# A change to a kernel

A Trainium2 kernel in raw Bass. Each change is traced through the code before it is run; then its result is given, and at the end why.

## The inputs

The reference program's inputs, by name, type and shape:

~~~text
L0_attn_x: float32 [8, 512, 256]
L0_attn_norm_w: float32 [256]
L0_attn_norm_b: float32 [256]
L0_attn_in_w: float32 [256, 1024]
L0_attn_in_b: float32 [1024]
L0_attn_conv_w: float32 [512, 4]
L0_attn_conv_b: float32 [512]
L0_attn_bc_w: float32 [512, 32]
L0_attn_bc_b: float32 [32]
L0_attn_dtr_w: float32 [512, 16]
L0_attn_dtr_b: float32 [16]
L0_attn_dt_w: float32 [16, 512]
L0_attn_dt_b: float32 [512]
L0_attn_out_w: float32 [512, 256]
L0_attn_out_b: float32 [256]
L0_ffn_wqkv: float32 [2, 256, 1536]
L0_ffn_q_scale: float32 [2, 64]
L0_ffn_k_scale: float32 [2, 64]
L0_ffn_wo: float32 [2, 512, 256]
L0_ffn_ln_g: float32 [2, 256]
L0_ffn_ln_b: float32 [2, 256]
L0_ffn_w1: float32 [2, 256, 1364]
L0_ffn_b1: float32 [2, 1364]
L0_ffn_w2: float32 [2, 682, 256]
L0_ffn_b2: float32 [2, 256]
L1_attn_Wq: float32 [256, 1024]
L1_attn_Wk: float32 [256, 1024]
L1_attn_Wv: float32 [256, 1024]
L1_attn_Wf: float32 [256, 1024]
L1_attn_Wb: float32 [256, 16]
L1_attn_A_log: float32 [16]
L1_attn_dt_bias: float32 [1024]
L1_attn_Wg: float32 [256, 1024]
L1_attn_bg: float32 [1024]
L1_attn_Wo: float32 [1024, 256]
L1_attn_norm_w: float32 [64]
L1_ffn_W1: float32 [1024, 256]
L1_ffn_W2: float32 [256, 1024]
L1_ffn_ln_g: float32 [256]
L1_ffn_ln_b: float32 [256]
L1_ffn_router_W: float32 [128, 256]
L1_ffn_router_b: float32 [128]
L1_ffn_raw_U: float32 [128, 256]
L1_ffn_raw_V: float32 [128, 256]
L1_ffn_gamma: float32 [1, 1, 256]
~~~

## The kernel

This version passes the check below. Parts that the changes do not touch are left out, as marked.

~~~python
from contextlib import ExitStack
import numpy as np
import concourse.bass as bass
from concourse import mybir
F32 = mybir.dt.float32
ACT = mybir.ActivationFunctionType
ALU = mybir.AluOpType
AX = mybir.AxisListType.X
P = 128
B, L, H = 8, 512, 256
NT = L // P
HC = H // P
LN_EPS = 1e-5
INNER, NS, CONV, DTR = 512, 16, 4, 16
IC = INNER // P
DEPTH, NH, DH, WIN = 2, 8, 64, 128
FI = NH * DH
FC = FI // P
HID = int(H * 4 * 2 / 3)
UC = -(-HID // P)
LAST = HID - (UC - 1) * P
QK_SCALE = 8.0
LH, LD = 16, 64
KD = LH * LD
KC = KD // P
NB, FF, TOPK, TAU, UNIT_EPS = 128, 1024, 8, 10.0, 1e-6
FFC = FF // P
# ... lines 28 to 44 left out
    after = (i[None, :] > i[:, None]).astype(np.float32)
# ... lines 46 to 51 left out
CONST_AT = {}
# ... lines 53 to 58 left out
    def __init__(self, products, banks, filled, emptied):
        self.banks, self.filled_sem, self.emptied_sem = banks, filled, emptied
        self.place, self.by, self.nth, count = {}, [], [], {}
        for i, (key, engine) in enumerate(products):
            assert key not in self.place, key
            self.place[key] = i
            count[engine] = count.get(engine, 0) + 1
            self.by.append(engine)
            self.nth.append(count[engine])
    def bank(self, key):
        return self.banks[self.place[key] % len(self.banks)]
    def claim(self, pe, key):
        before = self.place[key] - len(self.banks)
        if before >= 0:
            pe.wait_ge(self.emptied_sem[self.by[before]], self.nth[before])
        return self.bank(key)
    def filled(self, eng, key):
        eng.wait_ge(self.filled_sem, self.place[key] + 1)
        return self.bank(key)
    def emptied(self, eng, key):
        i = self.place[key]
        eng.wait_ge(self.emptied_sem[self.by[i]], self.nth[i])
class Chain:
    def __init__(self, eng, sem):
        self.eng, self.sem, self.count = eng, sem, 0
    def __call__(self, instruction):
        self.count += 1
        instruction.then_inc(self.sem, 1)
        self.eng.wait_ge(self.sem, self.count)
def split3(ap, n):
    return ap.rearrange("p (a b) -> p a b", a=n)
def spread(column, shape):
    return column.unsqueeze(2).to_broadcast(shape)
def end_of_turn(eng, arrived, go):
    eng.drain().then_inc(arrived, 1)
    eng.wait_ge(go, 1)
    eng.sem_clear(go)
ATT = [(l, t) for l in range(DEPTH) for t in range(NT)]
PAIRS = FC
STEPS = [(n, c) for n in range(NS) for c in range(IC)]
SEGMENTS = {}
# ... lines 100 to 105 left out
def chunks(segment, place, places=4):
    first, n = SEGMENTS.get(segment, (0, 0))
    per = -(-n // places)
    skip = places - -(-n // per) if n else places
    if place < skip:
        return range(0)
    at = (place - skip) * per
    return range(first + at, first + min(n, at + per))
def segment_rows(segment):
    first, n = SEGMENTS.get(segment, (0, 0))
    return range(first * 2 // IC, (first + n) * 2 // IC)
def score_heads(p):
    return [4 * (p // 2) + 2 * i + p % 2 for i in range(2)]
def block_products():
    out = []
    for l in range(DEPTH):
        out += [(("hT", l, c), "act") for c in range(HC)]
        for t in range(NT):
            out += [(("q", l, t), "dve"), (("k", l, t), "dve"), (("v", l, t), "act"),
                    (("qT", l, t), "act"), (("kT", l, t), "act")]
            out += [(("s", l, t, p), "dve") for p in range(PAIRS)]
            out += [(("pT", l, t, p), "act") for p in range(PAIRS)]
            out += [(("o", l, t), "dve"), (("oT", l, t), "act"), (("wo", l, t), "dve")]
        out += [(("nT", l, c), "act") for c in range(HC)]
        for f in range(UC):
            out += [(("gate", l, f), "act"), (("up", l, f), "dve")]
        out += [(("down", l, t), "dve") for t in range(NT)]
    return out
def ssm_products():
    out = [(("zT", c), "act") for c in range(HC)]
    out += [(("xb", f), "act") for f in range(IC)]
    out += [(("B",), "act"), (("C",), "act"), (("R",), "act")]
    out += [(("dt", c), "dve") for c in range(IC)] + [(("mean",), "dve")]
    for n in range(NS):
        out += [(("Brow", n), "act"), (("Crow", n), "dve")]
    out += [(("z", f), "act") for f in range(IC)] + [(("ssm", t), "dve") for t in range(NT)]
    return out
def stage_one(nc, w, mid, consts):
    with ExitStack() as ctx:
        def sb(name, shape, dt=F32):
            return ctx.enter_context(nc.sbuf_tensor("one_" + name, shape, dt))
        turn_sems = []
        def sem(name, per_turn=True):
            s = ctx.enter_context(nc.semaphore("one_" + name))
            if per_turn:
                turn_sems.append(s)
            return s
        ps = ctx.enter_context(nc.psum_tensor("one_ps", [P, 8, 512], F32))
        ident = sb("ident", [P, P])[:]
# ... lines 155 to 161 left out
        ones = sb("ones", [1, P])
# ... lines 163 to 167 left out
        cols, at = {}, 0
# ... lines 169 to 193 left out
        scratch = sb("scratch", [P, 2, L])
# ... lines 195 to 203 left out
        nmax = sb("nmax", [P, 2, 2])
        rsum = sb("rsum", [P, 2, NH])
        rinv = sb("rinv", [P, NH])
        zT = sb("zT", [P, HC, L])
        xb = sb("xb", [P, IC, L + CONV - 1])
        y = sb("y", [P, IC, L])
        xa = sb("xa", [P, IC, L])
        dt = sb("dt", [P, IC, L])
        bcr = sb("bcr", [NS, 3, L])
        brow = sb("brow", [P, 2, L])
        decay = sb("decay", [P, 4, L])
        st = sb("st", [P, 4, L])
        wload = sem("wload", False)
        setup = sem("setup", False)
        arrived = sem("arrived")
        go = {e: sem("go_" + e, False) for e in ("pe", "act", "dve", "pool")}
        FB = Banks(block_products(), [ps[:, i, :] for i in range(4)], sem("blk_filled"),
                   {"act": sem("blk_act_emptied"), "dve": sem("blk_dve_emptied")})
        MB = Banks(ssm_products(), [ps[:, 4 + i, :] for i in range(4)], sem("ssm_filled"),
                   {"act": sem("ssm_act_emptied"), "dve": sem("ssm_dve_emptied")})
        x_loaded = sem("x_loaded")
        stored = sem("stored")
        shifted = sem("shifted")
        x_again = sem("x_again")
# ... lines 228 to 238 left out
        p_ready = sem("p_ready")
        n_ready = sem("n_ready")
        out_ready = sem("out_ready")
        conv_ready = sem("conv_ready")
        xa_ready = sem("xa_ready")
        pre_ready = sem("pre_ready")
        e_ready = sem("e_ready")
        sp_ready = sem("sp_ready")
        dt_ready = sem("dt_ready")
        decay_ready = sem("decay_ready")
        bx_ready = sem("bx_ready")
        scanned = sem("scanned")
        hc_ready = sem("hc_ready")
        y_added = sem("y_added")
        zs_ready = sem("zs_ready")
        gated_ready = sem("gated_ready")
        def const(name):
            a, n = CONST_AT[name]
            return consts[:, a:a + n]
        weight_loads = [
            (ident, const("ident")), (window[:], const("window")), (rope_table, const("rope")), (in_w[:], w["L0_attn_in_w"].rearrange("(c p) n -> p c n", p=P)),
            (out_w[:], w["L0_attn_out_w"].rearrange("(c p) n -> p c n", p=P)),
            (bc_w[:], w["L0_attn_bc_w"].rearrange("(c p) n -> p c n", p=P)),
# ... lines 262 to 318 left out
        def _(pe):
            def mm(out, lhsT, rhs, first, last):
                return pe.matmul(out, lhsT, rhs, start=first, stop=last)
            def close(product, banks):
                product.then_inc(banks.filled_sem, 1)
            def turn(banks, key, source, n):
                bank = banks.claim(pe, key)
                for i in range(n):
                    last = pe.transpose(bank[:, i * P:(i + 1) * P], source(i), ident)
                close(last, banks)
            def ssm_inputs():
                pe.wait_ge(zn_ready, NT)
                for c in range(HC):
                    turn(MB, ("zT", c), lambda t: xs[:, t, c * P:(c + 1) * P], NT)
                ssm_project("xb", 0)
            def ssm_project(name, first_chunk):
                MB.emptied(pe, ("zT", HC - 1))
                for f in range(IC):
                    bank = MB.claim(pe, (name, f))
                    at = (first_chunk + f) * P
                    for c in range(HC):
                        last = mm(bank, in_w[:, c, at:at + P], zT[:, c, :], c == 0, c == HC - 1)
                    close(last, MB)
            def ssm_rates():
# ... lines 343 to 349 left out
                for c in range(IC):
                    bank = MB.claim(pe, ("dt", c))
                    close(mm(bank, dt_w[:, c * P:(c + 1) * P], bcr[:, 2, :], True, True), MB)
                bank = MB.claim(pe, ("mean",))
                pe.wait_ge(dt_ready, IC)
                for c in range(IC):
                    last = mm(bank[0:NS, :], mean_w[:], dt[:, c, :], c == 0, c == IC - 1)
                close(last, MB)
            def ssm_row(n):
                if n == 0:
                    MB.emptied(pe, ("mean",))
                pick = ident[0:NS, n:n + 1].to_broadcast([NS, P])
                for i, name in enumerate(("Brow", "Crow")):
                    bank = MB.claim(pe, (name, n))
                    close(mm(bank, pick, bcr[:, i, :], True, True), MB)
            def features(l):
                if l == 0:
                    pe.wait_ge(xn_ready, NT)
                else:
                    FB.emptied(pe, ("down", l - 1, NT - 1))
                for c in range(HC):
                    turn(FB, ("hT", l, c), lambda t: xf[:, t, c * P:(c + 1) * P], NT)
            def project(l, t):
                FB.emptied(pe, ("hT", l, HC - 1))
                for i, name in enumerate("qkv"):
                    bank = FB.claim(pe, (name, l, t))
                    for c in range(HC):
                        last = mm(bank, hT[:, c, t * P:(t + 1) * P], wqkv[:, l, c, i * FI:(i + 1) * FI],
                                  c == 0, c == HC - 1)
                    close(last, FB)
            def turn_qk(l, t):
                g = l * NT + t
                for i, name in enumerate(("qT", "kT")):
                    pe.wait_ge(qk_ready, 2 * g + i + 1)
                    turn(FB, (name, l, t), lambda p: qk[:, i, p * P:(p + 1) * P], PAIRS)
            def scores(l, t):
                g = l * NT + t
                FB.emptied(pe, ("kT", l, t))
                for p in range(PAIRS):
                    bank = split3(FB.claim(pe, ("s", l, t, p)), 2)
                    for h, head in enumerate(score_heads(p)):
                        rows = slice(head % 2 * DH, (head % 2 + 1) * DH)
                        for k in range(0 if t else 1, 2):
                            last = mm(bank[:, h, k * P:(k + 1) * P], qT[rows, head // 2, :],
                                      kT[rows, (g + k - 1) % 2, head // 2, :], True, True)
                    close(last, FB)
            def turn_p(l, t):
                g = l * NT + t
                for p in range(PAIRS):
                    bank = FB.claim(pe, ("pT", l, t, p)).rearrange("p (h k q) -> p h k q", h=2, k=2)
                    pe.wait_ge(p_ready, g * PAIRS + p + 1)
                    for h in range(2):
                        for k in range(0 if t else 1, 2):
                            last = pe.transpose(bank[:, h, k, :], sm[:, p % 2, h, k * P:(k + 1) * P], ident)
                    close(last, FB)
            def attend(l, t):
                g = l * NT + t
                bank = FB.claim(pe, ("o", l, t))
                FB.emptied(pe, ("pT", l, t, PAIRS - 1))
                for h in range(NH):
                    for k in range(0 if t else 1, 2):
                        last = mm(bank[:, h * DH:(h + 1) * DH], pT[:, h, k, :],
                                  vv[:, (g + k - 1) % 2, h * DH:(h + 1) * DH], k == 0 or t == 0, k == 1)
                close(last, FB)
            def attend_out(l, t):
                FB.emptied(pe, ("o", l, t))
                turn(FB, ("oT", l, t), lambda c: orow[:, c * P:(c + 1) * P], FC)
                bank = FB.claim(pe, ("wo", l, t))
                FB.emptied(pe, ("oT", l, t))
                for c in range(FC):
                    last = mm(bank[:, 0:H], oT[:, c, :], wo[:, l, c, :], c == 0, c == FC - 1)
                close(last, FB)
            def ffn_in(l):
                pe.wait_ge(n_ready, (l + 1) * NT)
                for c in range(HC):
                    turn(FB, ("nT", l, c), lambda t: xs[:, t, c * P:(c + 1) * P], NT)
            def ffn_hidden(l, f):
                if f == 0:
                    FB.emptied(pe, ("nT", l, HC - 1))
                m = P if f < UC - 1 else LAST
                for name, at in (("gate", HID), ("up", 0)):
                    bank = FB.claim(pe, (name, l, f))
                    for c in range(HC):
                        last = mm(bank[0:m, :], w1[:, l, c, at + f * P:at + f * P + m], hT[:, c, c:c + L],
                                  c == 0, c == HC - 1)
                    close(last, FB)
            def ffn_down(l):
                FB.emptied(pe, ("up", l, UC - 1))
                for t in range(NT):
                    bank = FB.claim(pe, ("down", l, t))
                    for f in range(UC):
                        m = P if f < UC - 1 else LAST + 1
                        last = mm(bank[:, 0:H], u[0:m, f, t * P:(t + 1) * P], w2[0:m, l, f, :],
                                  f == 0, f == UC - 1)
                    close(last, FB)
            def ssm_out():
                pe.wait_ge(gated_ready, IC)
                for t in range(NT):
                    bank = MB.claim(pe, ("ssm", t))[:, 0:H]
                    for c in range(IC):
                        mm(bank, y[:, c, t * P:(t + 1) * P], out_w[:, c, :], c == 0, False)
                    close(mm(bank, ones[:], out_b[:], False, True), MB)
# ... lines 452 to 485 left out
        def _(act):
            def run(out, src, func, **kw):
                return nc.scalar.activation(out, src, func, **kw)
            def ssm_prepare():
# ... lines 490 to 501 left out
                for c in range(IC):
                    MB.emptied(act, ("dt", c))
                    run(dt[:, c, :], dt[:, c, :], ACT.Exp).then_inc(e_ready, 1)
                for c in range(IC):
                    act.wait_ge(e_ready, c + 1)
                    run(dt[:, c, :], dt[:, c, :], ACT.Ln, bias=one[:]).then_inc(sp_ready, 1)
            def take_rows(segment):
                for n in segment_rows(segment):
                    src = MB.filled(act, ("Brow", n))
                    if n >= 2:
                        act.wait_ge(bx_ready, IC * (n - 1))
                    run(brow[:, n % 2, :], src, ACT.Copy).then_inc(MB.emptied_sem["act"], 1)
            def decays(chunk_range):
                for j in chunk_range:
                    for i in (2 * j, 2 * j + 1):
                        n, c = STEPS[i]
                        if i == 0:
                            act.wait_ge(dt_ready, IC)
                        if i >= 4:
                            act.wait_ge(scanned, i - 3)
                        run(decay[:, i % 4, :], dt[:, c, :], ACT.Exp, scale=-(n + 1.0)).then_inc(decay_ready, 1)
            def features(l):
                for c in range(HC):
                    run(hT[:, c, c:c + L], FB.filled(act, ("hT", l, c)), ACT.Copy)\
                        .then_inc(FB.emptied_sem["act"], 1)
            def squares(l, t):
                g = l * NT + t
                for i, name in enumerate("qk"):
                    bank = FB.filled(act, (name, l, t))
                    if 2 * g + i >= 1:
                        act.wait_ge(ssq_ready, 2 * g + i)
                    run(sq, bank, ACT.Square).then_inc(sq_ready, 1)
                bank = FB.filled(act, ("v", l, t))
                run(vv[:, g % 2, :], bank, ACT.Copy).then_inc(FB.emptied_sem["act"], 1)
# ... lines 536 to 541 left out
                def exps(p):
                    act.wait_ge(smax_ready, g * PAIRS + p + 1)
                    for h, head in enumerate(score_heads(p)):
                        s = sm[:, p % 2, h, lo:2 * P]
                        last = run(s, s, ACT.Exp, bias=nmax[:, p % 2, h:h + 1],
                                   accum_out=rsum[:, g % 2, head:head + 1])
                    last.then_inc(p_ready, 1)
                def take(p):
                    src = FB.filled(act, ("pT", l, t, p)).rearrange("p (h k q) -> p h k q", h=2, k=2)
                    k = 0 if t else 1
                    first, last = score_heads(p)
                    run(pT[:, first:last + 1:2, k:2, :], src[:, :, k:2, :], ACT.Copy)\
                        .then_inc(FB.emptied_sem["act"], 1)
# ... lines 555 to 611 left out
        def _(dve):
            chain = Chain(dve, dve_chain)
            norms = [0]
            def tt(out, a, b, op):
                return nc.vector.tensor_tensor(out, a, b, op)
            def norm(src, dst, signal):
# ... lines 618 to 622 left out
                chain(last)
                nc.vector.tensor_scalar(var[:], mv[:, :, 1], LN_EPS, None, ALU.add).then_inc(var_ready, 1)
                norms[0] += 1
                dve.wait_ge(rstd_ready, norms[0])
                for t in range(NT):
                    nc.vector.tensor_scalar(dst[:, t, :], src[:, t, :], mv[:, t, 0:1], rstd[:, t:t + 1],
                                            ALU.subtract, ALU.mult).then_inc(signal, 1)
            def ssm_prepare():
                for k in range(CONV):
# ... lines 632 to 642 left out
                for c in range(IC):
                    nc.vector.tensor_scalar(dt[:, c, :], MB.filled(dve, ("dt", c)), cols["dt_b"][:, c:c + 1],
                                            20.0, ALU.add, ALU.min).then_inc(MB.emptied_sem["dve"], 1)
                for c in range(IC):
                    dve.wait_ge(sp_ready, c + 1)
                    nc.vector.tensor_scalar(dt[:, c, :], dt[:, c, :], 0.001, 0.1, ALU.max, ALU.min)\
                        .then_inc(dt_ready, 1)
                MB.emptied(dve, ("B",))
                tt(bcr[:, 0, :], bcr[:, 0, :], MB.filled(dve, ("mean",))[0:NS, :], ALU.mult)\
                    .then_inc(MB.emptied_sem["dve"], 1)
            def scans(chunk_range):
                for j in chunk_range:
                    pair = (2 * j, 2 * j + 1)
                    for i in pair:
                        dve.wait_ge(decay_ready, i + 1)
                        dve.wait_ge(bx_ready, i + 1)
                        s = st[:, i % 4, :]
                        nc.vector.tensor_tensor_scan(s, decay[:, i % 4, :], s, 0.0, ALU.mult, ALU.add)\
                            .then_inc(scanned, 1)
                    for i in pair:
                        n, c = STEPS[i]
                        crow = MB.filled(dve, ("Crow", n))
                        dve.wait_ge(scanned, i + 1)
                        dst = y[:, c, :] if n == 0 else st[:, i % 4, :]
                        ins = tt(dst, st[:, i % 4, :], crow, ALU.mult)
                        ins.then_inc(MB.emptied_sem["dve"] if c == IC - 1 else hc_ready, 1)
            def rotate(l, t):
                g = l * NT + t
# ... lines 671 to 687 left out
                for i in range(2):
                    rows = qk[:, i, :].rearrange("p (h d) -> p h d", h=NH)
                    dve.wait_ge(rnorm_ready, 2 * g + i + 1)
                    tt(rows, rows, spread(rnorm[:, i, :], [P, NH, DH]), ALU.mult).then_inc(qk_ready, 1)
            def attention(l, t):
                g = l * NT + t
                lo = 0 if t else P
                scans(chunks((l, t), 0))
                for p in range(PAIRS):
# ... lines 697 to 702 left out
                    tt(s, bank[:, :, lo:2 * P], window[:, lo:2 * P].unsqueeze(1)
                       .to_broadcast([P, 2, 2 * P - lo]), ALU.add).then_inc(FB.emptied_sem["dve"], 1)
                    FB.emptied(dve, ("s", l, t, p))
                    nc.vector.tensor_reduce(nmax[:, p % 2, :], s, AX, ALU.max, negate=True).then_inc(smax_ready, 1)
                    if p % 2:
                        scans(chunks((l, t), 1 + p // 2))
# ... lines 709 to 717 left out
            def add_rows(key, t):
                tt(xf[:, t, :], xf[:, t, :], FB.filled(dve, key)[:, 0:H], ALU.add)\
                    .then_inc(FB.emptied_sem["dve"], 1)
            def ffn(l):
# ... lines 722 to 724 left out
                for f in range(UC):
# ... lines 726 to 729 left out
                    nc.vector.scalar_tensor_tensor(
                        out=u[0:m, f, :], in0=bank[0:m, :], scalar=cols["b1"][0:m, at:at + 1],
                        in1=gl[0:m, f % 2, :], op0=ALU.add, op1=ALU.mult).then_inc(FB.emptied_sem["dve"], 1)
                    if f == 2:
                        scans(chunks((l, "ffn"), 1, 2))
                for t in range(NT):
                    add_rows(("down", l, t), t)
            dve.memset(xb[:], 0.0)
            dve.memset(hT[:], 0.0)
            dve.memset(hid[32:64, (UC - 1) * L:UC * L], 1.0)
            dve.memset(zeros[:], 0.0)
            dve.memset(ones[:], 1.0)
            dve.memset(one[:], 1.0)
            dve.memset(neghalf[:], -0.5)
            dve.memset(mean_w[:], 1.0 / INNER)
            dve.wait_ge(wload, 16 * len(weight_loads))
            table = rope_table.rearrange("p (k t d) -> p k t d", k=4, t=NT)
            for l in range(DEPTH):
                for i in range(2):
                    s = scales[:, i, l, :]
                    flip = split3(s, 2)[:, ::-1, :]
                    tt(rope[:, l, 2 * i], table[:, 2 * i], s.unsqueeze(1).to_broadcast([P, NT, DH]), ALU.mult)
                    for t in range(NT):
                        ins = tt(split3(rope[:, l, 2 * i + 1, t], 2), split3(table[:, 2 * i + 1, t], 2), flip,
                                 ALU.mult)
            ins.then_inc(setup, 1)
# ... lines 756 to 783 left out
        def _(pool):
            norms, tiles = [0], [0]
            def inverse_roots():
                norms[0] += 1
                pool.wait_ge(var_ready, norms[0])
                nc.gpsimd.tensor_tensor(rstd[:], var[:], neghalf[:, 0:NT], ALU.pow).then_inc(rstd_ready, 1)
            def inverse_norms(g):
                for i in range(2):
                    pool.wait_ge(ssq_ready, 2 * g + i + 1)
                    nc.gpsimd.tensor_scalar(ssq[:, i, :], ssq[:, i, :], 1e-24, None, ALU.max)\
                        .then_inc(pool_chain, 1)
                    pool.wait_ge(pool_chain, 2 * g + i + 1)
                    nc.gpsimd.tensor_tensor(rnorm[:, i, :], ssq[:, i, :], neghalf[:], ALU.pow)\
                        .then_inc(rnorm_ready, 1)
            def inputs(j):
                for i in (2 * j, 2 * j + 1):
                    n, c = STEPS[i]
                    MB.emptied(pool, ("Brow", n))
                    if i >= 4 + IC:
                        pool.wait_ge(y_added, i - 4 - IC + 1)
                    nc.gpsimd.tensor_tensor(st[:, i % 4, :], brow[:, n % 2, :], xa[:, c, :], ALU.mult)\
                        .then_inc(bx_ready, 1)
            def product_ready(i):
                n, c = STEPS[i]
                if c == IC - 1:
                    MB.emptied(pool, ("Crow", n))
                else:
                    pool.wait_ge(hc_ready, n * (IC - 1) + c + 1)
            def sums(j):
                for i in (2 * j, 2 * j + 1):
                    n, c = STEPS[i]
                    product_ready(i)
                    if n == 0:
                        continue
                    if n >= 2:
                        pool.wait_ge(y_added, i - 2 * IC + 1)
                    nc.gpsimd.tensor_tensor(y[:, c, :], y[:, c, :], st[:, i % 4, :], ALU.add).then_inc(y_added, 1)
            def segment(key, between=None, halfway=None):
                first, n = SEGMENTS.get(key, (0, 0))
                if n:
                    inputs(first)
                if between:
                    between()
                for j in range(first, first + n):
                    if j + 1 < first + n:
                        inputs(j + 1)
                    sums(j)
                    if halfway and j == first + n // 2 - 1:
                        halfway()
            pool.wait_ge(setup, 1)
            with pool.Fori(0, B):
# ... lines 835 to 841 left out
                segment("tail")
                pool.wait_ge(y_added, (NS - 1) * IC)
                for f in range(IC):
                    MB.emptied(pool, ("z", f))
# ... lines 846 to 848 left out
QUAD = 4
HALF = KD // 2
def score_quad(j):
    return [2 * (QUAD * (j // 2) + i) + j % 2 for i in range(QUAD)]
def mixer_products():
    out = [(("xT", c), "act") for c in range(HC)] + [(("nT", c), "act") for c in range(HC)]
    out += [(("r",), "dve")] + [(("q", f), "act") for f in range(KC)]
    out += [(("beta",), "act"), (("hl",), "dve"), (("nq",), "dve")]
    out += [(("h", f), "act") for f in range(FFC)] + [(("hzT",), "act")]
    def keys_values(t):
        return [((name, t, i), "act") for name in "kv" for i in range(2)]
    def finish(t):
        return [(("oT", t, i), "act") for i in range(2)] + [(("y", t), "dve")]
    out += keys_values(0)
    for t in range(NT):
        out += [(("kT", t, i), "act") for i in range(2)]
        out += [(("s", t, j), "dve") for j in range(LH // QUAD)]
        out += finish(t - 1) if t else []
        out += [((name, t, i), "act") for name in "fg" for i in range(2)]
        out += keys_values(t + 1) if t + 1 < NT else []
        out += [(("o", t, i), "dve") for i in range(2)]
        out += [(("u", t, i), "dve") for i in range(2)] if t + 1 < NT else []
    return out + finish(NT - 1)
def stage_two(nc, w, mid, result, consts):
    with ExitStack() as ctx:
        def sb(name, shape, dt=F32):
            return ctx.enter_context(nc.sbuf_tensor("two_" + name, shape, dt))
        turn_sems = []
        def sem(name, per_turn=True):
            s = ctx.enter_context(nc.semaphore("two_" + name))
            if per_turn:
                turn_sems.append(s)
            return s
        ps = ctx.enter_context(nc.psum_tensor("two_ps", [P, 8, 512], F32))
        first = CONST_AT["after"][0]
        cst = sb("cst", [P, _at - first])
        ident_sb = sb("ident", [P, P])
        def const(name):
            a, n = CONST_AT[name]
            return cst[:, a - first:a - first + n]
        ident = ident_sb[:]
        wk, wv, wf, wg, wq = [sb("w" + n, [P, HC, KD]) for n in "kvfgq"]
        wb = sb("wb", [P, HC, LH])
        wo = sb("wo", [P, KC, H])
        w1t = sb("w1t", [P, HC, FF])
        w2t = sb("w2t", [P, FFC, H])
        router = sb("router", [P, HC, NB])
        ubasis = sb("ubasis", [P, H])
        uT = sb("uT", [P, HC, NB])
        vbasis = sb("vbasis", [P, H])
        gamma = sb("gamma", [P, H])
        rows = sb("rows", [1, 2 * KD + NB])
        ones = sb("ones", [1, P])
        one = sb("one", [P, 1])
        neghalf = sb("neghalf", [P, NT * LH])
        col = sb("col", [P, 2 * HC + 1])
        rate = sb("rate", [P, LH + LH // 2])
        decay_s = sb("decay_s", [P, LH, P])
        decay_q = sb("decay_q", [P, LH // 2, P])
        decay_k = sb("decay_k", [P, LH])
        decay_all = sb("decay_all", [P, LH // 2])
        unit = sb("unit", [P, 4])
        xi = sb("xi", [P, NT, H])
        xn = sb("xn", [P, NT, H])
        zn = sb("zn", [P, NT, H])
        xT = sb("xT", [P, HC, L])
        squares = xn[:, 0, :]
        nT = sb("nT", [P, HC, L])
        qT = sb("qT", [P, KC, L])
        big = sb("big", [P, KC, L])
        beta = sb("beta", [P, NT, LH])
        qnorm = sb("qnorm", [P, NT, LH])
        r = sb("r", [P, NT, NB])
        rest = zn[:, :, 0:NB]
        alpha = zn[:, :, NB:2 * NB]
        top = sb("top", [P, NT, TOPK])
        mass = sb("mass", [P, 4, NT])
        hzT = nT[:, 0, :]
        k = sb("k", [P, 2, KD])
        v = sb("v", [P, 2, KD])
        vt = sb("vt", [P, KD])
        sqs = sb("sqs", [P, KD])
        kn = sb("kn", [P, LH])
        on = sb("on", [P, LH])
# ... lines 933 to 935 left out
        g = sb("g", [P, KD])
        gate = sb("gate", [P, KD])
        state = sb("state", [P, LH // 2, LD])
        o = sb("o", [P, KD])
        oT = sb("oT", [P, KC, P])
        stat = sb("stat", [P, NT, 6])
        mv = sb("mv", [P, NT, 2])
        var = sb("var", [P, NT])
        rstd = sb("rstd", [P, NT])
        wload = sem("wload", False)
        memset_done = sem("memset_done", False)
        prep = {e: sem("prep_" + e, False) for e in ("act", "dve", "pool", "pe")}
        arrived = sem("arrived")
        go = {e: sem("go_" + e, False) for e in ("pe", "act", "dve", "pool")}
        BK = Banks(mixer_products(), [ps[:, i, :] for i in range(8)], sem("filled"),
                   {"act": sem("act_emptied"), "dve": sem("dve_emptied")})
        x_loaded = sem("x_loaded")
        stored = sem("stored")
        dve_chain = sem("dve_chain")
        pool_chain = sem("pool_chain")
        var_ready = sem("var_ready")
        rstd_ready = sem("rstd_ready")
# ... lines 958 to 979 left out
        def wide(name):
            return w[name].rearrange("(c p) n -> p c n", p=P)
# ... lines 982 to 998 left out
        LOADED = 16 * len(weight_loads)
# ... lines 1000 to 1019 left out
        def _(pe):
            def mm(out, lhsT, rhs, first, last):
                return pe.matmul(out, lhsT, rhs, start=first, stop=last)
            def close(product):
                product.then_inc(BK.filled_sem, 1)
            def turn(key, source, n):
                bank = BK.claim(pe, key)
                for i in range(n):
                    last = pe.transpose(bank[:, i * P:(i + 1) * P], source(i), ident)
                close(last)
            def columns(name, weights, src, n):
                for f in range(n):
                    bank = BK.claim(pe, (name, f))
                    for c in range(HC):
                        last = mm(bank, weights[:, c, f * P:(f + 1) * P], src[:, c, :], c == 0, c == HC - 1)
                    close(last)
            def token_rows(key, t, weights, bias=None):
                bank = BK.claim(pe, key)
                for c in range(HC):
                    last = mm(bank, xT[:, c, t * P:(t + 1) * P], weights[:, c, :], c == 0,
                              c == HC - 1 and bias is None)
                if bias is not None:
                    last = mm(bank, ones[:], bias, False, True)
                close(last)
            def routing():
                BK.emptied(pe, ("nT", HC - 1))
                bank = BK.claim(pe, ("r",))
                for t in range(NT):
                    at = slice(t * P, (t + 1) * P)
                    for c in range(HC):
                        mm(bank[:, at], nT[:, c, at], router[:, c, :], c == 0, False)
                    last = mm(bank[:, at], ones[:], rows[:, 2 * KD:], False, True)
                close(last)
            def small_products():
                bank = BK.claim(pe, ("beta",))
                for t in range(NT):
                    for c in range(HC):
                        last = mm(bank[:, t * LH:(t + 1) * LH], xT[:, c, t * P:(t + 1) * P], wb[:, c, :],
                                  c == 0, c == HC - 1)
                close(last)
                bank = BK.claim(pe, ("hl",))
                for t in range(NT):
                    at = slice(t * P, (t + 1) * P)
                    for c in range(HC):
                        last = mm(bank[:, at], xT[:, c, at], uT[:, c, :], c == 0, c == HC - 1)
                close(last)
                bank = BK.claim(pe, ("nq",))
                pe.wait_ge(qsq_ready, KC)
                for t in range(NT):
                    for j in range(KC):
                        at = t * LH + 2 * j
                        last = mm(bank[:, at:at + 2], big[:, j, t * P:(t + 1) * P], const("heads"), True, True)
                close(last)
            def keys_values(t):
                for name, weights in (("k", wk), ("v", wv)):
                    for i in range(2):
                        token_rows((name, t, i), t, weights[:, :, i * HALF:(i + 1) * HALF])
            def finish(t):
                pe.wait_ge(o_ready, t + 1)
                for i in range(2):
                    turn(("oT", t, i), lambda c: o[:, (4 * i + c) * P:(4 * i + c + 1) * P], 4)
                bank = BK.claim(pe, ("y", t))[:, 0:H]
                at = slice(t * P, (t + 1) * P)
                BK.emptied(pe, ("oT", t, 1))
                for f in range(FFC):
                    mm(bank, big[:, f, at], w2t[:, f, :], f == 0, False)
                for c in range(KC):
                    mm(bank, oT[:, c, :], wo[:, c, :], False, False)
                close(mm(bank, hzT[:, at], vbasis[:], False, True))
# ... lines 1089 to 1094 left out
            with pe.Fori(0, B):
# ... lines 1096 to 1110 left out
                for t in range(NT):
# ... lines 1112 to 1114 left out
                        turn(("kT", t, i), lambda c: k[:, t % 2, (4 * i + c) * P:(4 * i + c + 1) * P], 4)
                    BK.emptied(pe, ("kT", t, 1))
                    for j in range(LH // QUAD):
                        bank = BK.claim(pe, ("s", t, j))
                        for i, h in enumerate(score_quad(j)):
                            part = slice(h % 2 * LD, (h % 2 + 1) * LD)
                            last = mm(bank[:, i * P:(i + 1) * P], kT[part, h // 2, :], qT[part, h // 2, at],
                                      True, True)
                        close(last)
                    if t:
                        finish(t - 1)
                    for name, weights, b0 in (("f", wf, 0), ("g", wg, KD)):
                        for i in range(2):
                            token_rows((name, t, i), t, weights[:, :, i * HALF:(i + 1) * HALF],
                                       rows[:, b0 + i * HALF:b0 + (i + 1) * HALF])
                    if t + 1 < NT:
                        keys_values(t + 1)
                    pe.wait_ge(v_ready, t + 1)
                    BK.emptied(pe, ("s", t, LH // QUAD - 1))
                    if t:
                        pe.wait_ge(qd_ready, t)
                        BK.emptied(pe, ("u", t - 1, 1))
                    for i in range(2):
                        bank = BK.claim(pe, ("o", t, i))
                        part = slice(i * LD, (i + 1) * LD)
                        for j in range(LH // 2):
                            out, h = bank[:, j * LD:(j + 1) * LD], 2 * j + i
                            if t:
                                mm(out, qd[part, j, :], state[part, j, :], True, False)
                            last = mm(out, sm[:, h, :], v[:, t % 2, h * LD:(h + 1) * LD], t == 0, True)
                        close(last)
# ... lines 1146 to 1156 left out
        def _(act):
            def run(out, src, func, **kw):
                return nc.scalar.activation(out, src, func, **kw)
            def take(dst, key, func, **kw):
                src = BK.filled(act, key)
                if len(dst.shape) == 3:
                    src = src[:, 0:dst.shape[1] * dst.shape[2]].rearrange("p (a b) -> p a b", a=dst.shape[1])
                run(dst, src, func, **kw).then_inc(BK.emptied_sem["act"], 1)
            def keys_values(t):
                if t >= 2:
                    BK.filled(act, ("u", t - 2, 1))
                for name, dst in (("k", k), ("v", v)):
                    for i in range(2):
                        take(dst[:, t % 2, i * HALF:(i + 1) * HALF], (name, t, i), ACT.Silu)
            def finish(t):
                if t:
                    BK.filled(act, ("y", t - 1))
                for i in range(2):
                    take(oT[:, 4 * i:4 * i + 4, :], ("oT", t, i), ACT.Copy)
# ... lines 1176 to 1190 left out
            with act.Fori(0, B):
# ... lines 1192 to 1204 left out
                for f in range(FFC):
                    take(big[:, f, :], ("h", f), ACT.Gelu)
                take(hzT, ("hzT",), ACT.Copy)
                keys_values(0)
                for t in range(NT):
                    if t:
                        BK.filled(act, ("s", t - 1, LH // QUAD - 1))
                    for i in range(2):
                        take(kT[:, 4 * i:4 * i + 4, :], ("kT", t, i), ACT.Copy)
                    if t:
                        finish(t - 1)
                        BK.emptied(act, ("o", t - 1, 1))
                    for i in range(2):
                        take(g[:, i * HALF:(i + 1) * HALF], ("f", t, i), ACT.Sigmoid)
                    if t:
                        act.wait_ge(gated, t)
                    for i in range(2):
                        take(gate[:, i * HALF:(i + 1) * HALF], ("g", t, i), ACT.Sigmoid)
                    if t + 1 < NT:
                        keys_values(t + 1)
                finish(NT - 1)
                end_of_turn(act, arrived, go["act"])
        @block.vector
        def _(dve):
            chain = Chain(dve, dve_chain)
            norms = [0]
            def tt(out, a, b, op):
                return nc.vector.tensor_tensor(out, a, b, op)
            def by_head(ap):
                return ap.rearrange("p (h d) -> p h d", d=LD)
            def norm(src, dst, signal):
# ... lines 1236 to 1240 left out
                chain(last)
                nc.vector.tensor_scalar(var[:], mv[:, :, 1], LN_EPS, None, ALU.add).then_inc(var_ready, 1)
                norms[0] += 1
                dve.wait_ge(rstd_ready, norms[0])
                for t in range(NT):
                    nc.vector.tensor_scalar(dst[:, t, :], src[:, t, :], mv[:, t, 0:1], rstd[:, t:t + 1],
                                            ALU.subtract, ALU.mult).then_inc(signal, 1)
            def route():
                nc.vector.tensor_scalar(r[:], split3(BK.filled(dve, ("r",)), NT), -TAU, TAU, ALU.max, ALU.min)\
# ... lines 1250 to 1269 left out
                BK.emptied(dve, ("hl",))
                tt(rest, rest, spread(mass[:, 3, :], [P, NT, NB]), ALU.mult).then_inc(hz_ready, 1)
            def add_result(t):
                tt(xi[:, t, :], xi[:, t, :], BK.filled(dve, ("y", t))[:, 0:H], ALU.add)\
                    .then_inc(BK.emptied_sem["dve"], 1)
            def output_sums(t):
                dve.wait_ge(osq_ready, t + 1)
                nc.vector.reduce_sum(on[:], by_head(sqs[:]), AX).then_inc(osum_ready, 1)
            def output_norm(t):
                dve.wait_ge(gated, t + 1)
                dve.wait_ge(on_ready, t + 1)
                tt(by_head(o[:]), by_head(o[:]), spread(on[:], [P, LH, LD]), ALU.mult).then_inc(o_ready, 1)
            dve.memset(one[:], 1.0)
            dve.memset(ones[:], 1.0)
            dve.memset(neghalf[:], -0.5).then_inc(memset_done, 1)
            dve.wait_ge(wload, LOADED)
            dve.wait_ge(prep["act"], 3)
            nc.vector.tensor_scalar(rate[:], rate[:], -1.0, -1e30, ALU.mult, ALU.max).then_inc(prep["dve"], 1)
            nc.vector.tensor_scalar(unit[:, 2:4], unit[:, 0:2], UNIT_EPS * UNIT_EPS, None, ALU.max)\
                .then_inc(prep["dve"], 1)
            nc.vector.tensor_scalar(rows[:, 0:KD], rows[:, 0:KD], -1.0, None, ALU.mult)
            nc.vector.tensor_scalar(wo[:], wo[:], col[:, 2 * HC:2 * HC + 1], None, ALU.mult)
            dve.wait_ge(prep["pool"], 1)
            nc.vector.scalar_tensor_tensor(out=vbasis[:], in0=vbasis[:], scalar=unit[:, 1:2], in1=gamma[:],
                                           op0=ALU.mult, op1=ALU.mult)
            nc.vector.tensor_scalar(ubasis[:], ubasis[:], unit[:, 0:1], None, ALU.mult).then_inc(prep["dve"], 1)
            dve.wait_ge(prep["pe"], 1)
            nc.vector.tensor_copy(uT[:], ps[:, 0, 0:HC * NB].rearrange("p (c n) -> p c n", c=HC))\
                .then_inc(prep["dve"], 1)
            dve.wait_ge(prep["dve"], 4)
            dve.wait_ge(prep["pool"], 2)
            with dve.Fori(0, B):
# ... lines 1302 to 1307 left out
                nc.vector.tensor_scalar(qnorm[:].rearrange("p t h -> p (t h)"), BK.filled(dve, ("nq",))[:, 0:NT * LH],
                                        1e-24, None, ALU.max).then_inc(BK.emptied_sem["dve"], 1)
                for t in range(NT):
                    if t:
# ... lines 1312 to 1355 left out
        def _(pool):
            steps = Chain(pool, pool_chain)
            norms = [0]
            def tt(out, a, b, op):
                return nc.gpsimd.tensor_tensor(out, a, b, op)
            def by_head(ap):
                return ap.rearrange("p (h d) -> p h d", d=LD)
            def inverse_roots():
                norms[0] += 1
                pool.wait_ge(var_ready, norms[0])
                tt(rstd[:], var[:], neghalf[:, 0:NT], ALU.pow).then_inc(rstd_ready, 1)
            def output_squares(t):
                BK.emptied(pool, ("o", t, 1))
                tt(sqs[:], o[:], o[:], ALU.mult).then_inc(osq_ready, 1)
            def output_gates(t):
                pool.wait_ge(osq_ready, t + 1)
                BK.emptied(pool, ("g", t, 1))
                tt(o[:], o[:], gate[:], ALU.mult).then_inc(gated, 1)
                pool.wait_ge(osum_ready, t + 1)
                steps(nc.gpsimd.tensor_scalar(on[:], on[:], 1.0 / LD, 1e-5, ALU.mult, ALU.add))
                tt(on[:], on[:], neghalf[:, 0:LH], ALU.pow).then_inc(on_ready, 1)
# ... lines 1377 to 1382 left out
            with pool.Fori(0, B):
# ... lines 1384 to 1386 left out
                for f in range(KC):
                    BK.emptied(pool, ("q", f))
                    tt(big[:, f, :], qT[:, f, :], qT[:, f, :], ALU.mult).then_inc(qsq_ready, 1)
                BK.emptied(pool, ("nq",))
                flat = qnorm[:].rearrange("p t h -> p (t h)")
# ... lines 1392 to 1418 left out
def kernel(**inputs):
# ... lines 1420 to 1423 left out
    def given(name, value):
        a = np.ascontiguousarray(value)
        arrays[f"in_{name}"] = a
        aps[name] = nc.dram_tensor(f"in_{name}", a.shape, mybir.dt.from_np(a.dtype), kind="ExternalInput").ap()
# ... lines 1428 to 1434 left out
    mid = nc.dram_tensor("mid", (B, L, H), F32, kind="Internal").ap()
    result = nc.dram_tensor("result", (B, L, H), F32, kind="ExternalOutput").ap()
# ... lines 1437 to 1441 left out
~~~

## The check

Each version is built for the chip and then run in the instruction-level simulator with its race detector on. The run must end, and the outputs must be finite and agree with the reference within bounds. A version can fail by a data race, a semaphore race, a deadlock, NaN or inf, wrong values, a read of memory that it has not written, or a refusal by the build. The simulator fills memory that was never written with NaN and refuses most reads of bytes that still belong to an earlier tile.

## Change 1, to the kernel above

~~~diff
--- before.py
+++ after.py
@@ -3,6 +3,7 @@
 import concourse.bass as bass
 from concourse import mybir
 F32 = mybir.dt.float32
+BF16 = mybir.dt.bfloat16
 ACT = mybir.ActivationFunctionType
 ALU = mybir.AluOpType
 AX = mybir.AxisListType.X
@@ -11,6 +12,7 @@
 NT = L // P
 HC = H // P
 LN_EPS = 1e-5
+PART_ROWS = 65
 INNER, NS, CONV, DTR = 512, 16, 4, 16
 IC = INNER // P
 DEPTH, NH, DH, WIN = 2, 8, 64, 128
@@ -210,11 +212,16 @@
         xa = sb("xa", [P, IC, L])
         dt = sb("dt", [P, IC, L])
         bcr = sb("bcr", [NS, 3, L])
+        rounded = bcr[:, 2, :].bitcast(BF16).rearrange("p (i t) -> p i t", i=2)
+        left = scratch[0:NS]
+        bc3 = sb("bc3", [64 + NS, 2, L], BF16)
+        pick3 = sb("pick3", [64 + NS, NS], BF16)
         brow = sb("brow", [P, 2, L])
         decay = sb("decay", [P, 4, L])
         st = sb("st", [P, 4, L])
         wload = sem("wload", False)
         setup = sem("setup", False)
+        setup_chain = sem("setup_chain", False)
         arrived = sem("arrived")
         go = {e: sem("go_" + e, False) for e in ("pe", "act", "dve", "pool")}
         FB = Banks(block_products(), [ps[:, i, :] for i in range(4)], sem("blk_filled"),
@@ -245,6 +252,7 @@
         e_ready = sem("e_ready")
         sp_ready = sem("sp_ready")
         dt_ready = sem("dt_ready")
+        bc_split = sem("bc_split")
         decay_ready = sem("decay_ready")
         bx_ready = sem("bx_ready")
         scanned = sem("scanned")
@@ -357,11 +365,11 @@
                 close(last, MB)
             def ssm_row(n):
                 if n == 0:
-                    MB.emptied(pe, ("mean",))
-                pick = ident[0:NS, n:n + 1].to_broadcast([NS, P])
+                    pe.wait_ge(bc_split, 1)
+                pick = pick3[:, n:n + 1].to_broadcast([64 + NS, P])
                 for i, name in enumerate(("Brow", "Crow")):
                     bank = MB.claim(pe, (name, n))
-                    close(mm(bank, pick, bcr[:, i, :], True, True), MB)
+                    close(mm(bank, pick, bc3[:, i, :], True, True), MB)
             def features(l):
                 if l == 0:
                     pe.wait_ge(xn_ready, NT)
@@ -650,6 +658,13 @@
                 MB.emptied(dve, ("B",))
                 tt(bcr[:, 0, :], bcr[:, 0, :], MB.filled(dve, ("mean",))[0:NS, :], ALU.mult)\
                     .then_inc(MB.emptied_sem["dve"], 1)
+                MB.emptied(dve, ("mean",))
+                rows = bcr[:, 0:2, :]
+                chain(nc.vector.tensor_copy(bc3[0:NS], rows))
+                chain(tt(left, rows, bc3[0:NS], ALU.subtract))
+                chain(nc.vector.tensor_copy(rounded, left))
+                nc.vector.tensor_copy(bc3[32:32 + NS], rounded)
+                tt(bc3[64:64 + NS], left, rounded, ALU.subtract).then_inc(bc_split, 1)
             def scans(chunk_range):
                 for j in chunk_range:
                     pair = (2 * j, 2 * j + 1)
@@ -738,11 +753,16 @@
             dve.memset(hT[:], 0.0)
             dve.memset(hid[32:64, (UC - 1) * L:UC * L], 1.0)
             dve.memset(zeros[:], 0.0)
+            prepare = Chain(dve, setup_chain)
+            prepare(dve.memset(bc3[:], 0.0))
+            prepare(dve.memset(pick3[:], 0.0))
             dve.memset(ones[:], 1.0)
             dve.memset(one[:], 1.0)
             dve.memset(neghalf[:], -0.5)
             dve.memset(mean_w[:], 1.0 / INNER)
             dve.wait_ge(wload, 16 * len(weight_loads))
+            for i in range(3):
+                nc.vector.tensor_copy(pick3[32 * i:32 * i + NS, :], ident[0:NS, 0:NS])
             table = rope_table.rearrange("p (k t d) -> p k t d", k=4, t=NT)
             for l in range(DEPTH):
                 for i in range(2):
@@ -863,9 +883,9 @@
     for t in range(NT):
         out += [(("kT", t, i), "act") for i in range(2)]
         out += [(("s", t, j), "dve") for j in range(LH // QUAD)]
-        out += finish(t - 1) if t else []
         out += [((name, t, i), "act") for name in "fg" for i in range(2)]
         out += keys_values(t + 1) if t + 1 < NT else []
+        out += finish(t - 1) if t else []
         out += [(("o", t, i), "dve") for i in range(2)]
         out += [(("u", t, i), "dve") for i in range(2)] if t + 1 < NT else []
     return out + finish(NT - 1)
@@ -897,8 +917,8 @@
         uT = sb("uT", [P, HC, NB])
         vbasis = sb("vbasis", [P, H])
         gamma = sb("gamma", [P, H])
-        rows = sb("rows", [1, 2 * KD + NB])
-        ones = sb("ones", [1, P])
+        bias3 = sb("bias3", [PART_ROWS, 2 * KD + NB], BF16)
+        ones = sb("ones", [PART_ROWS, P], BF16)
         one = sb("one", [P, 1])
         neghalf = sb("neghalf", [P, NT * LH])
         col = sb("col", [P, 2 * HC + 1])
@@ -916,6 +936,8 @@
         nT = sb("nT", [P, HC, L])
         qT = sb("qT", [P, KC, L])
         big = sb("big", [P, KC, L])
+        rows = big[0:1].rearrange("p c t -> p (c t)")[:, 0:2 * KD + NB]
+        rounded = xn[0:1].rearrange("p t h -> p (t h)").bitcast(BF16)[:, 0:HALF]
         beta = sb("beta", [P, NT, LH])
         qnorm = sb("qnorm", [P, NT, LH])
         r = sb("r", [P, NT, NB])
@@ -945,6 +967,7 @@
         wload = sem("wload", False)
         memset_done = sem("memset_done", False)
         prep = {e: sem("prep_" + e, False) for e in ("act", "dve", "pool", "pe")}
+        setup_chain = sem("setup_chain", False)
         arrived = sem("arrived")
         go = {e: sem("go_" + e, False) for e in ("pe", "act", "dve", "pool")}
         BK = Banks(mixer_products(), [ps[:, i, :] for i in range(8)], sem("filled"),
@@ -1048,7 +1071,7 @@
                     at = slice(t * P, (t + 1) * P)
                     for c in range(HC):
                         mm(bank[:, at], nT[:, c, at], router[:, c, :], c == 0, False)
-                    last = mm(bank[:, at], ones[:], rows[:, 2 * KD:], False, True)
+                    last = mm(bank[:, at], ones[:], bias3[:, 2 * KD:], False, True)
                 close(last)
             def small_products():
                 bank = BK.claim(pe, ("beta",))
@@ -1121,14 +1144,14 @@
                             last = mm(bank[:, i * P:(i + 1) * P], kT[part, h // 2, :], qT[part, h // 2, at],
                                       True, True)
                         close(last)
-                    if t:
-                        finish(t - 1)
                     for name, weights, b0 in (("f", wf, 0), ("g", wg, KD)):
                         for i in range(2):
                             token_rows((name, t, i), t, weights[:, :, i * HALF:(i + 1) * HALF],
-                                       rows[:, b0 + i * HALF:b0 + (i + 1) * HALF])
+                                       bias3[:, b0 + i * HALF:b0 + (i + 1) * HALF])
                     if t + 1 < NT:
                         keys_values(t + 1)
+                    if t:
+                        finish(t - 1)
                     pe.wait_ge(v_ready, t + 1)
                     BK.emptied(pe, ("s", t, LH // QUAD - 1))
                     if t:
@@ -1212,7 +1235,6 @@
                     for i in range(2):
                         take(kT[:, 4 * i:4 * i + 4, :], ("kT", t, i), ACT.Copy)
                     if t:
-                        finish(t - 1)
                         BK.emptied(act, ("o", t - 1, 1))
                     for i in range(2):
                         take(g[:, i * HALF:(i + 1) * HALF], ("f", t, i), ACT.Sigmoid)
@@ -1222,6 +1244,8 @@
                         take(gate[:, i * HALF:(i + 1) * HALF], ("g", t, i), ACT.Sigmoid)
                     if t + 1 < NT:
                         keys_values(t + 1)
+                    if t:
+                        finish(t - 1)
                 finish(NT - 1)
                 end_of_turn(act, arrived, go["act"])
         @block.vector
@@ -1281,13 +1305,22 @@
                 tt(by_head(o[:]), by_head(o[:]), spread(on[:], [P, LH, LD]), ALU.mult).then_inc(o_ready, 1)
             dve.memset(one[:], 1.0)
             dve.memset(ones[:], 1.0)
+            prepare = Chain(dve, setup_chain)
+            prepare(dve.memset(bias3[:], 0.0))
             dve.memset(neghalf[:], -0.5).then_inc(memset_done, 1)
             dve.wait_ge(wload, LOADED)
             dve.wait_ge(prep["act"], 3)
             nc.vector.tensor_scalar(rate[:], rate[:], -1.0, -1e30, ALU.mult, ALU.max).then_inc(prep["dve"], 1)
             nc.vector.tensor_scalar(unit[:, 2:4], unit[:, 0:2], UNIT_EPS * UNIT_EPS, None, ALU.max)\
                 .then_inc(prep["dve"], 1)
-            nc.vector.tensor_scalar(rows[:, 0:KD], rows[:, 0:KD], -1.0, None, ALU.mult)
+            prepare(nc.vector.tensor_scalar(rows[:, 0:KD], rows[:, 0:KD], -1.0, None, ALU.mult))
+            for at in range(0, 2 * KD + NB, HALF):
+                cut = slice(at, min(at + HALF, 2 * KD + NB))
+                piece = rounded[:, 0:cut.stop - cut.start]
+                for i in range(3):
+                    prepare(nc.vector.tensor_copy(piece, rows[:, cut]))
+                    prepare(nc.vector.tensor_copy(bias3[32 * i:32 * i + 1, cut], piece))
+                    prepare(tt(rows[:, cut], rows[:, cut], piece, ALU.subtract))
             nc.vector.tensor_scalar(wo[:], wo[:], col[:, 2 * HC:2 * HC + 1], None, ALU.mult)
             dve.wait_ge(prep["pool"], 1)
             nc.vector.scalar_tensor_tensor(out=vbasis[:], in0=vbasis[:], scalar=unit[:, 1:2], in1=gamma[:],
~~~

### Trace

1. The hunks, in order.
 - `BF16` and `PART_ROWS = 65`: constants.
 - Stage one buffers: `rounded` (a view of `bcr[:, 2, :]`), `left` (a view of `scratch`), new `bc3` [80, 2, 512] and `pick3` [80, 16] in bf16.
 - New semaphores: `setup_chain` (kept across turns) and `bc_split` (per turn).
 - `ssm_row`: the wait on `("mean",)` becomes `bc_split`; operands become `pick3` and `bc3`.
 - DVE `ssm_prepare`: five instructions form the split.
 - DVE setup: two memsets and three copies.
 - `mixer_products`, PE and ACT: `finish(t - 1)` moves behind `keys_values(t + 1)`.
 - Stage two: `bias3` [65, 2176] and `ones` [65, 128] in bf16; `rows` becomes a view of `big`, `rounded` a view of `xn`; DVE setup splits `rows`.

2. Shapes of the first split. `bcr[:, 2, :]` is [16, 512] fp32, 2048 bytes a partition. As bf16 it is 1024 elements, and `"p (i t) -> p i t", i=2` gives [16, 2, 512], the shape of `rows = bcr[:, 0:2, :]` and of `left`. The outputs start at partitions 0, 32 and 64. Both SBUF inputs of each `tt` start at partition 0, so the quadrant hazard the Trainium skill gives for two-input Vector instructions does not arise.

3. Does `rounded` overwrite the rates while the PE still reads them? The dt matmuls read `bcr[:, 2, :]`. DVE has already passed `MB.filled(dve, ("mean",))`, a PE product closed after the four dt products. TensorE matmuls complete in program order, so that read is finished. Is row 1 (C) written by then? DVE also waited `sp_ready` up to IC, raised by ACT after its takes; parts of `ssm_prepare` and `ssm_rates` are left out, but R follows C in the act list and the dt product consumes R.

4. Dependencies within the split. The first three instructions go through `chain`, each waited to completion. `MB.emptied(dve, ("mean",))` precedes them, so the scaled row 0 has landed. The copy into `bc3[32:48]` and the last `tt` both read finished `rounded` and write disjoint partitions. Only the last increments `bc_split`. Does that cover the copy? The Trainium skill calls the VectorE queue strict FIFO, and the printed setup relies on the same engine order with `ins.then_inc(setup, 1)` after many `tt`s. The increment therefore stands for both.

5. `ssm_row` operands. K is 80. Partitions 16..31 and 48..63 are zero from the memsets of `bc3` and `pick3`; these are chained before the later overwrites, and the ident copies follow `wload`. Row n of the three groups is selected with weight 1, so the fp32 bank receives hi + mid + low, about 24 bits. The output is 512 fp32, one bank. The removed mean wait is implied, since `bc_split` comes after it on DVE. DVE waits on nothing from the PE between, so no cycle forms.

6. `left` lies in `scratch`, some of whose other users are in left-out lines. Printed users of similarly sized areas (`sm`, `gl`) act in attention and ffn. Could ACT touch `scratch` while DVE holds it? The printed lines do not name an ACT writer of it in this window. This stays a residual risk, not a finding.

7. Next turn: `bc3` is rewritten by DVE only after `end_of_turn`, behind all PE reads. `dve_chain` is raised and waited in trace order. `setup_chain` is used only before the loop, so its count of 2 is never repeated.

8. Product order in stage two. For a middle t the list is kT 0-1, s 2-5, f 6-7, g 8-9, k/v 10-13, oT 14-15, y 16, o 17-18, u 19-20. PE issues kT, s, f and g, `keys_values`, `finish`, o, u. ACT takes kT, f, g, k/v, oT. Both match, so every `nth` count refers to the right increment. The DVE subsequence s, y, o, u is unchanged.

9. Bank claims, eight back: k (10) needs s (2), v (13) needs s (5), oT (14, 15) needs f, y (16) needs g (8), o needs g (9) and k (10), u needs 11 and 12. The next kT needs 13 and 14, s needs 15 to 18, f needs u 19 and 20. Can s(t) wait behind y(t-1) on DVE? Its list places s(t) first, and the counts depend on that. ACT's g take waits `gated >= t`, raised by `output_gates(t - 1)`, which needs o(t-1) and g(t-1), both earlier. `keys_values(t + 1)` waits u(t-1), also earlier. At t = 3 there is no k/v and the list still agrees. No cycle results.

10. Waits lost by moving ACT's `finish(t - 1)`: previously f, g and k/v takes followed oT(t-1) being filled. Now `g` is guarded by `BK.emptied(act, ("o", t - 1, 1))`, `gate` by `gated`, and slot (t+1)%2 of `k` and `v` by `("u", t - 1, 1)`. `oT` reuse is guarded by `("y", t - 2)`. On the PE side, `o` is read for oT(t-1) before y(t-1) fills, and DVE adds y(t-1) before it takes o(t). Each printed overwrite has its own guard; readers of `g` in left-out lines are not shown.

11. `rows` is `big[0:1]` flattened to 4096 fp32, cut at 2176. It is loaded before `wload`. The first printed in-turn writer of `big` is Pool after `("q", f)`, which depends on the DVE norm, after all setup on that queue. `rounded` is xn's first 512 bf16 on partition 0, 1024 bytes, exactly partition 0 of `squares`. Does ACT still write `squares` in setup? DVE waits `prep["act"]` at 3 and then reads `unit[:, 0:2]`, the apparent result of those squares. The ACT lines themselves are left out.

12. The loop cuts 0..512, 512..1024, up to 2048..2176; the last piece has 128 columns. Each of three rounds copies, stores at partition 0, 32 or 64, and subtracts, all chained. The negation of 0:KD is chained before. The other partitions of `bias3` are zero, and `ones` is 1 on all 65, so the K = 65 product adds the three parts once. Both matmul operands are bf16; PSUM stays fp32. PE's first use, in `routing`, follows nT, hence the DVE norm, hence the split.

13. Space: stage one gains 2048 + 32 bytes a partition. Stage two drops 8704 and 512 and gains 4352 and 256, so it shrinks. The full total cannot be formed.

14. Weighing: no certain fault was met. The riskiest new access is `left` in `scratch` (with `rounded` in `xn` next). DVE's own chain orders its use of `left`, while some other users stay unseen; `rounded` is closed by `dve.wait_ge(prep["act"], 3)`. The forecast is a pass, with a race over an aliased buffer as the main alternative.

Verdict before the run: it passes the check (chance of passing: 80 in 100).

### Result

The version passed the check.

## Why change 1 passed

A near version failed with a data race:

~~~text
RaceCondition: Single-core race (core 0)
WRITE(one_pick3) without proper synchronization with prior op WRITE(one_pick3) which is DVE instruction #6, but this WRITE is only synchronized with DVE instructions through #0.
Prior Instruction I-1799 : DVE Memset out=[dt.uint32@one_pick3_set:[[8, 80], [1, 8]]] mode=Const constant=0 
Current Instruction I-1805 : DVE TensorCopy wait:S[one_wload]>=704 out=[dt.bfloat16@one_pick3_set:[[16, 16], [1, 16]]] in=[dt.float32@one_ident_set:[[128, 16], [1, 16]]] 
~~~

From that version to this one:

~~~diff
--- before.py
+++ after.py
@@ -222,4 +222,5 @@
         wload = sem("wload", False)
         setup = sem("setup", False)
+        setup_chain = sem("setup_chain", False)
         arrived = sem("arrived")
         go = {e: sem("go_" + e, False) for e in ("pe", "act", "dve", "pool")}
@@ -753,6 +754,7 @@
             dve.memset(hid[32:64, (UC - 1) * L:UC * L], 1.0)
             dve.memset(zeros[:], 0.0)
-            dve.memset(bc3[:], 0.0)
-            dve.memset(pick3[:], 0.0)
+            prepare = Chain(dve, setup_chain)
+            prepare(dve.memset(bc3[:], 0.0))
+            prepare(dve.memset(pick3[:], 0.0))
             dve.memset(ones[:], 1.0)
             dve.memset(one[:], 1.0)
@@ -966,4 +968,5 @@
         memset_done = sem("memset_done", False)
         prep = {e: sem("prep_" + e, False) for e in ("act", "dve", "pool", "pe")}
+        setup_chain = sem("setup_chain", False)
         arrived = sem("arrived")
         go = {e: sem("go_" + e, False) for e in ("pe", "act", "dve", "pool")}
@@ -1303,5 +1306,6 @@
             dve.memset(one[:], 1.0)
             dve.memset(ones[:], 1.0)
-            dve.memset(bias3[:], 0.0)
+            prepare = Chain(dve, setup_chain)
+            prepare(dve.memset(bias3[:], 0.0))
             dve.memset(neghalf[:], -0.5).then_inc(memset_done, 1)
             dve.wait_ge(wload, LOADED)
@@ -1310,12 +1314,12 @@
             nc.vector.tensor_scalar(unit[:, 2:4], unit[:, 0:2], UNIT_EPS * UNIT_EPS, None, ALU.max)\
                 .then_inc(prep["dve"], 1)
-            chain(nc.vector.tensor_scalar(rows[:, 0:KD], rows[:, 0:KD], -1.0, None, ALU.mult))
+            prepare(nc.vector.tensor_scalar(rows[:, 0:KD], rows[:, 0:KD], -1.0, None, ALU.mult))
             for at in range(0, 2 * KD + NB, HALF):
                 cut = slice(at, min(at + HALF, 2 * KD + NB))
                 piece = rounded[:, 0:cut.stop - cut.start]
                 for i in range(3):
-                    chain(nc.vector.tensor_copy(piece, rows[:, cut]))
-                    chain(nc.vector.tensor_copy(bias3[32 * i:32 * i + 1, cut], piece))
-                    chain(tt(rows[:, cut], rows[:, cut], piece, ALU.subtract))
+                    prepare(nc.vector.tensor_copy(piece, rows[:, cut]))
+                    prepare(nc.vector.tensor_copy(bias3[32 * i:32 * i + 1, cut], piece))
+                    prepare(tt(rows[:, cut], rows[:, cut], piece, ALU.subtract))
             nc.vector.tensor_scalar(wo[:], wo[:], col[:, 2 * HC:2 * HC + 1], None, ALU.mult)
             dve.wait_ge(prep["pool"], 1)
~~~

The easiest break is in DVE setup, where one engine writes the same bytes twice: `dve.memset(pick3[:], 0.0)`, then the copies from `ident` into `pick3[32 * i:32 * i + NS, :]`.

The near version had the bare memset. Its message names the pair: I-1799, the Memset of `one_pick3`, and I-1805, the TensorCopy into it, "only synchronized with DVE instructions through #0". I-1805 did wait on `one_wload`, but loads raise that semaphore, so it says nothing about the memset. The rule, from the message: a later DVE write to the same bytes needs the earlier one known complete first, by a wait or an explicit drain. The Trainium skill says likewise that back-to-back Vector instructions do not make a same-engine read-after-write safe.

In the passing version `prepare(dve.memset(pick3[:], 0.0))` increments `setup_chain` and `Chain` waits for the count, 2, before the copies. The memset of `bc3` is chained too, before the split overwrites its rows.

In stage two `prepare(dve.memset(bias3[:], 0.0))` does the same for `bias3`. The loop's `chain` also became `prepare`, so setup counts go to a semaphore made with `per_turn` False. The message shown stops in stage one, so it does not say what `dve_chain` would have done there.

The trace in hindsight. Step 5 decided it: the memsets "are chained before the later overwrites"; step 12 chains the `bias3` loop.

Step 4 says of the queue's "strict FIFO" that "The increment therefore stands for both". FIFO is issue order; the Trainium skill warns that the next Vector instruction can start before the earlier one finishes, and the message refuses issue order for overlapping writes. The pass shows the checker accepted the later increment covering the copy into `bc3[32:32 + NS]`, not that FIFO alone proves it on a chip.

Steps 3, 6, 10 and 11 leaned on left-out lines; the pass settles `left` in `scratch` and `rounded` in `xn` for the simulator only. Step 9's claims and step 12's cuts recount correctly.

To carry over. When a change clears a buffer and later overwrites part of it on VectorE, check for a wait or an explicit drain that shows the clear complete; a wait on a load semaphore in between does not by itself order the two writes.
